# Graph attention and normalised graph convolution, each with residual layer norm

A Trainium2 kernel in raw Bass, and a series of changes to it. Each change is traced through the code, then its result is given.

The kernel builds fp8 copies of the adjacency in `adjT` and its symmetrised form in `S8`, then runs sixteen attention heads over eight PSUM banks `pb[0]` to `pb[7]`, one bank per group of two row blocks. For each head the scalar engine and DVE write a comparison mask into one of two `masks` slots, GpSimd writes fp16 high and low parts into one of two `vals` slots, and PE multiplies them. The scalar engine copies out the low parts in `lows`, DVE adds them to the high parts in `take`, and GpSimd normalises in `finish`. After the heads come the output projection, ELU, layer norm, two products with `S8` and `adjT`, and a second layer norm. All ordering between engines is by counted semaphores such as `group_done`, `masked`, `vals_ok`, `banks_free`, `r_free` and `fin`.

## The reference

~~~python
import numpy as np
import jax
import jax.numpy as jnp
def _softmax(x, axis=-1):
    return jax.nn.softmax(x, axis=axis)
def _gelu(x):
    return jax.nn.gelu(x, approximate=True)
def _silu(x):
    return jax.nn.silu(x)
def _sigmoid(x):
    return jax.nn.sigmoid(x)
def _layernorm(x, axis=-1, eps=1e-05):
    m = jnp.mean(x, axis=axis, keepdims=True)
    v = jnp.var(x, axis=axis, keepdims=True)
    return (x - m) / jnp.sqrt(v + eps)
def _scatter_add(tgt, idx, src, axis=0):
    return tgt.at[idx].add(src)
def _segment_sum(src, seg, n):
    return jax.ops.segment_sum(src, seg, n)
kernel_name = 'mk_adj_resnorm_d2_adj_r2_a782b7'
def setup_inputs(seed: int=0):
    np.random.seed(seed)
    _w = jnp.asarray
    def _rec_inputs():
        import jax
        import jax.numpy as jnp
        _gk = jax.random.key(seed)
        x = -0.0002928 + 1 * jax.random.normal(jax.random.fold_in(_gk, 1), (2048, 512), jnp.float32)
        _a = jax.random.bernoulli(jax.random.fold_in(_gk, 2), 0.00390625, (2048, 2048))
        _af = _a.astype(jnp.float32)
        adj = _af
        return (x, adj)
    x, adj = _rec_inputs()
    def _L0_gnn_setup():
        import jax, jax.numpy as jnp
        import numpy as np
        N = 2048
        D_IN = 512
        H = 16
        DH = D_IN // H
        ALPHA = 0.2
        MASK_VAL = -65500.0
        key = jax.random.key(seed)
        ks = jax.random.split(key, 7)
        x = jax.random.normal(ks[0], (N, D_IN), dtype=jnp.float32)
        adj = jax.random.randint(ks[1], (N, N), 0, 2).astype(jnp.float32)
        s = 1.0 / np.sqrt(D_IN)
        W_seq = jax.random.normal(ks[2], (D_IN, D_IN), dtype=jnp.float32) * s
        a1 = jax.random.normal(ks[3], (DH,), dtype=jnp.float32) / np.sqrt(DH)
        a2 = jax.random.normal(ks[4], (DH,), dtype=jnp.float32) / np.sqrt(DH)
        W_out = jax.random.normal(ks[5], (D_IN, D_IN), dtype=jnp.float32) * s
        b_out = jax.random.normal(ks[6], (D_IN,), dtype=jnp.float32) * 0.01
        return {'x': x, 'adj': adj, 'W_seq': W_seq, 'a1': a1, 'a2': a2, 'W_out': W_out, 'b_out': b_out}
    _L0_gnn_all = _L0_gnn_setup()
    _L0_gnn_in = {k: v for k, v in _L0_gnn_all.items() if k in ('W_seq', 'a1', 'a2', 'W_out', 'b_out')}
    del _L0_gnn_all
    def _L1_gnn_setup():
        import jax, jax.numpy as jnp
        import numpy as np
        N = 4096
        D = 512
        def adjacent_mat(adj):
            adj = adj + jnp.eye(adj.shape[0], dtype=adj.dtype)
            deg = jnp.sum(adj, axis=1)
            dinv = jnp.where(deg > 0, deg ** (-0.5), 0.0).astype(adj.dtype)
            return dinv[:, None] * adj * dinv[None, :]
        key = jax.random.key(seed)
        k1, k2 = jax.random.split(key)
        x = jax.random.normal(k1, (N, D), dtype=jnp.float32)
        Coefficient2 = 1e-08 * jnp.ones((N, N), dtype=jnp.float32)
        A = jax.random.uniform(k2, (N, N), dtype=jnp.float32)
        return {'x': x, 'Coefficient2': Coefficient2, 'A': A}
    _L1_gnn_all = _L1_gnn_setup()
    _L1_gnn_in = {k: v for k, v in _L1_gnn_all.items() if k in ()}
    del _L1_gnn_all
    return {'x': x, 'adj': adj, 'L0_gnn_W_seq': _L0_gnn_in['W_seq'], 'L0_gnn_a1': _L0_gnn_in['a1'], 'L0_gnn_a2': _L0_gnn_in['a2'], 'L0_gnn_W_out': _L0_gnn_in['W_out'], 'L0_gnn_b_out': _L0_gnn_in['b_out']}
def reference(x, adj, L0_gnn_W_seq, L0_gnn_a1, L0_gnn_a2, L0_gnn_W_out, L0_gnn_b_out):
    import jax
    import jax.numpy as jnp
    def _L0_gnn_ref(x, adj, W_seq, a1, a2, W_out, b_out):
        import jax, jax.numpy as jnp
        import numpy as np
        N = 2048
        D_IN = 512
        H = 16
        DH = D_IN // H
        ALPHA = 0.2
        MASK_VAL = -65500.0
        seq = (x @ W_seq).reshape(N, H, DH)
        score1 = jnp.einsum('nhd,d->hn', seq, a1)
        score2 = jnp.einsum('nhd,d->hn', seq, a2)
        scores = score1[:, :, None] + score2[:, None, :]
        scores = jax.nn.leaky_relu(scores, negative_slope=ALPHA)
        scores = scores + (1.0 - adj)[None, :, :] * MASK_VAL
        attn = jax.nn.softmax(scores, axis=-1)
        hidden = jnp.einsum('hij,jhd->ihd', attn, seq).reshape(N, D_IN)
        hidden = hidden @ W_out + b_out
        return jax.nn.elu(hidden)
    def _L1_gnn_ref(x, Coefficient2, A):
        import jax, jax.numpy as jnp
        import numpy as np
        N = 4096
        D = 512
        def adjacent_mat(adj):
            adj = adj + jnp.eye(adj.shape[0], dtype=adj.dtype)
            deg = jnp.sum(adj, axis=1)
            dinv = jnp.where(deg > 0, deg ** (-0.5), 0.0).astype(adj.dtype)
            return dinv[:, None] * adj * dinv[None, :]
        A_c = jax.lax.stop_gradient(A)
        adj = adjacent_mat((A_c + A_c.T) * 0.5)
        y = Coefficient2 @ adj
        y = y @ x
        return y
    x = _layernorm(x + _L0_gnn_ref(x, adj, L0_gnn_W_seq, L0_gnn_a1, L0_gnn_a2, L0_gnn_W_out, L0_gnn_b_out), axis=-1)
    x = _layernorm(x + _L1_gnn_ref(x, adj, adj), axis=-1)
    return x
_drawn_inputs = setup_inputs
def setup_inputs(seed=0):
    import zlib
    import numpy as np
    out = dict(_drawn_inputs(seed))
    spreads = {}
    factors = {}
    for name, (base, spread) in spreads.items():
        noise = np.random.default_rng([zlib.crc32(name.encode()), seed]).standard_normal(out[name].shape)
        drawn = base * np.exp(spread * noise) if base else spread * noise
        out[name] = jnp.asarray(drawn.astype(out[name].dtype))
    for name, factor in factors.items():
        out[name] = (out[name] * factor).astype(out[name].dtype)
    return out
~~~

## The kernel

This version passes the check below.

~~~python
import concourse.bass as bass
from concourse import mybir
from contextlib import ExitStack
N, D, H = 2048, 512, 16
P = 128
NB = N // P
KB = D // P
DH = D // H
C = DH + 1
CH = 512
IPB = 2
NG = NB // IPB
VC = 2 * C
GC = 2 * VC
NACT = 9
NDVE = NB - NACT
LOW = 2.0 ** 11
VSCALE = 64.0
EPS = 1e-5
ALPHA = 0.2
fp32 = mybir.dt.float32
fp16 = mybir.dt.float16
fp8 = mybir.dt.float8e4
u8 = mybir.dt.uint8
i8 = mybir.dt.int8
u32 = mybir.dt.uint32
ALU = mybir.AluOpType
ACT = mybir.ActivationFunctionType
AX = mybir.AxisListType
ONE8 = 56.0
def build(nc, x, adj, w_seq, a1, a2, w_out, b_out, out):
    ctx = ExitStack()
    with ctx:
        def sb(name, shape, dt):
            return ctx.enter_context(nc.sbuf_tensor(name, shape, dt))
        def sem(name):
            return ctx.enter_context(nc.semaphore(name))
        K = 1024
        adjT = sb("adjT", [P, NB, N], u8)
        S8 = sb("S8", [P, NB, N], u8)
        big = sb("big", [P, 64 * K], u8)
        seq = sb("seq", [P, NB, H, C], fp32)
        rows = sb("rows", [P, 2, N], fp32)
        vals = sb("vals", [P, 2, NB, 3 * VC], fp16)
        R = sb("R", [P, NB, 2, C], fp32)
        Nm = sb("Nm", [P, NB, C], fp32)
        Wt = sb("Wt", [P, NB, C], fp32)
        bias = sb("bias", [P, D], fp32)
        up = sb("up", [P, NB, H], fp32)
        bcol = sb("bcol", [P, NB, H], fp32)
        negb = sb("negb", [P, NB, H], fp32)
        vv = sb("vv", [P, 2, NB, H], fp32)
        ident = sb("ident", [P, P], fp32)
        ident8 = sb("ident8", [P, P], fp8)
        low = sb("low", [P, 2, IPB, 2, C], fp32)
        recip = sb("recip", [P, NB], fp32)
        cneg1 = sb("cneg1", [P, NB], fp32)
        chalf = sb("chalf", [P, NB], fp32)
        cfac = sb("cfac", [P, 3], fp32)
        bmax = sb("bmax", [P, H], fp32)
        bmaxp = sb("bmaxp", [P, H], fp32)
        rsum = sb("rsum", [P, NB], fp32)
        empty = sb("empty", [P, NB], fp32)
        full = sb("full", [P, NB], fp32)
        degp = sb("degp", [P, NB, 4], fp32)
        deg = sb("deg", [P, NB], fp32)
        dinv = sb("dinv", [P, NB], fp32)
        stats = sb("stats", [P, 2, 6], fp32)
        mv = sb("mv", [P, 4, 2], fp32)
        rstd = sb("rstd", [P, 4], fp32)
        G8 = big[:, 0:32 * K].rearrange("p (b n) -> p b n", b=NB)
        stage = big[:, 32 * K:48 * K].bitcast(fp32).rearrange("p (s n) -> p s n", s=2)
        adjm = big[:, 48 * K:52 * K].rearrange("p (s n) -> p s n", s=2)
        xs = big[:, 52 * K:56 * K].bitcast(fp32).rearrange("p (s n) -> p s n", s=2)
        xT = big[:, 56 * K:60 * K].bitcast(fp32).rearrange("p (s k n) -> p s k n", s=2, k=KB)
        wab = big[:, 60 * K:60 * K + 512].bitcast(fp32).rearrange("p (k n) -> p k n", k=KB)
        a12 = big[:, 61 * K:61 * K + 256].bitcast(fp32).rearrange("p (s n) -> p s n", s=2)
        W = vals[:, :, :, :].rearrange("p s b c -> p (s b c)")[:, 0:4 * K].bitcast(fp32)\
            .rearrange("p (k n) -> p k n", k=KB)
        wtmp = rows[:, 0, :].rearrange("p (k n) -> p k n", k=KB)
        arow = rows[0:H, 1, :]
        masks = big[:, :].rearrange("p (s b n) -> p s b n", s=2, b=NB)
        z16 = big[:, 0:32 * K].bitcast(fp16).rearrange("p (b s n) -> p b s n", b=NB, s=2)
        r16 = big[:, 32 * K:64 * K].bitcast(fp16).rearrange("p (b s n) -> p b s n", b=NB, s=2)
        WO = big[:, 32 * K:40 * K].bitcast(fp32).rearrange("p (k n) -> p k n", k=KB)
        rf = rows[:, :, :].rearrange("p s n -> p (s n)")
        t1 = rf[:, 0:2048].rearrange("p (s n) -> p s n", s=4)
        t2 = rf[:, 2048:3072].rearrange("p (s n) -> p s n", s=2)
        t3 = rf[:, 3072:4096].rearrange("p (s n) -> p s n", s=2)
        vf = vals[:, :, :, :].rearrange("p s b c -> p (s b c)")[:, 0:6 * K].bitcast(fp32)
        hT = vf[:, 0:1024].rearrange("p (s k n) -> p s k n", s=2, k=KB)
        xres = vf[:, 1024:2048].rearrange("p (s n) -> p s n", s=2)
        o_sb = vf[:, 2048:3072].rearrange("p (s n) -> p s n", s=2)
        hid = seq[:, :, :, :].rearrange("p b h c -> p b (h c)")[:, :, 0:D]
        x1 = hid
        pb = [ctx.enter_context(nc.psum_tensor(f"pb{k}", [P, CH], fp32)) for k in range(8)]
        a_dram = nc.dram_tensor("a_rows", (H, N), fp32, kind="Internal").ap()
        w_in = sem("w_in")
        bias_in = sem("bias_in")
        x_in = [sem(f"x_in{k}") for k in range(2)]
        adj_in = [sem(f"adj_in{k}") for k in range(2)]
        consts = sem("consts")
        ones_in = sem("ones_in")
        wmul = sem("wmul")
        wab_ok = sem("wab_ok")
        x_turned = sem("x_turned")
        xT_ok = sem("xT_ok")
        seq_mm = sem("seq_mm")
        seq_ok = sem("seq_ok")
        ab_ok = sem("ab_ok")
        g_ok = sem("g_ok")
        g_done = sem("g_done")
        emp = sem("emp")
        adjm_ok = sem("adjm_ok")
        adj_turned = sem("adj_turned")
        adjT_act = sem("adjT_act")
        adjT_dve = sem("adjT_dve")
        s_turned = sem("s_turned")
        s_ok = sem("s_ok")
        arow_mm = sem("arow_mm")
        arow_ok = sem("arow_ok")
        arow_out = sem("arow_out")
        prep = sem("prep")
        bmax_p = sem("bmax_p")
        bmax_ok = sem("bmax_ok")
        e_in = sem("e_in")
        e_ok = sem("e_ok")
        scal_ok = sem("scal_ok")
        rows_in = [sem(f"rows_in{k}") for k in range(2)]
        act_masked = sem("act_masked")
        dve_cmp = sem("dve_cmp")
        masked = sem("masked")
        built = sem("built")
        vals_ok = sem("vals_ok")
        group_done = sem("group_done")
        low_ok = sem("low_ok")
        banks_free = sem("banks_free")
        r_free = sem("r_free")
        fin = sem("fin")
        deg_r = sem("deg_r")
        deg_ok = sem("deg_ok")
        wo_in = sem("wo_in")
        h_turned = sem("h_turned")
        hT_ok = sem("hT_ok")
        o_mm = sem("o_mm")
        xres_in = [sem(f"xres_in{k}") for k in range(2)]
        t_ok = sem("t_ok")
        m_ok = sem("m_ok")
        ex_ok = sem("ex_ok")
        elu_ok = sem("elu_ok")
        res_ok = sem("res_ok")
        st_ok = sem("st_ok")
        mv_ok = sem("mv_ok")
        var_ok = sem("var_ok")
        rstd_ok = sem("rstd_ok")
        x1_ok = sem("x1_ok")
        hi_ok = sem("hi_ok")
        lo32_ok = sem("lo32_ok")
        part_ok = sem("part_ok")
        p2_mm = sem("p2_mm")
        p2_low = sem("p2_low")
        p2_sum = sem("p2_sum")
        p2_y = sem("p2_y")
        o_ok = sem("o_ok")
        out_done = [sem(f"out_done{k}") for k in range(2)]
        block = ctx.enter_context(nc.Block())
        adj_v = adj.rearrange("(b p) n -> b p n", p=P)
        x_v = x.rearrange("(b p) n -> b p n", p=P)
        out_v = out.rearrange("(b p) n -> b p n", p=P)
        @block.sync
        def _(sp):
            sp.dma_start(W, w_seq.rearrange("(k p) n -> p k n", p=P)).then_inc(w_in, 16)
            sp.dma_start(a12[:, 0, :], a1.rearrange("(o d) -> o d", o=1).broadcast_to((P, DH))).then_inc(w_in, 16)
            sp.dma_start(a12[:, 1, :], a2.rearrange("(o d) -> o d", o=1).broadcast_to((P, DH))).then_inc(w_in, 16)
            sp.dma_start(bias[:, :], b_out.rearrange("(o d) -> o d", o=1).broadcast_to((P, D))).then_inc(bias_in, 16)
            for b in range(NB):
                if b >= 2:
                    sp.wait_ge(x_turned, b - 1)
                sp.dma_start(xs[:, b % 2, :], x_v[b]).then_inc(x_in[b % 2], 16)
                if b >= 2:
                    sp.wait_ge(g_ok, b - 1)
                    sp.wait_ge(adjm_ok, b - 1)
                sp.dma_start(stage[:, b % 2, :], adj_v[b]).then_inc(adj_in[b % 2], 16)
            sp.wait_ge(arow_ok, 4)
            sp.dma_start(a_dram, arow).then_inc(arow_out, 16)
            sp.wait_ge(arow_out, 16)
            for h in range(2):
                sp.dma_start(rows[:, h, :], a_dram[h:h + 1, :].broadcast_to((P, N))).then_inc(rows_in[h], 16)
            with sp.Fori(0, (H - 2) // 2) as hp:
                for k in range(2):
                    h = hp * 2 + k
                    sp.wait_ge(masked, hp * (2 * NB) + NB * (k + 1))
                    sp.dma_start(rows[:, k, :], a_dram[bass.ds(h + 2, 1), :].broadcast_to((P, N)))\
                      .then_inc(rows_in[k], 16)
            sp.wait_ge(group_done, NG * H)
            sp.dma_start(WO, w_out.rearrange("(k p) n -> p k n", p=P)).then_inc(wo_in, 16)
            sp.wait_ge(group_done, NG * (H + 1))
            for b in range(NB):
                if b >= 2:
                    sp.wait_ge(res_ok, b - 1)
                sp.dma_start(xres[:, b % 2, :], x_v[b]).then_inc(xres_in[b % 2], 16)
            for b in range(NB):
                sp.wait_ge(o_ok, b + 1)
                sp.dma_start(out_v[b], o_sb[:, b % 2, :]).then_inc(out_done[b % 2], 16)
            for k in range(2):
                sp.wait_ge(out_done[k], 16 * NB // 2)
        @block.gpsimd
        def _(pool):
            pool.memset(ident[:, :], 0.0).then_inc(consts, 1)
            pool.memset(cneg1[:, :], -1.0).then_inc(consts, 1)
            for k, value in enumerate((1.0, LOW, -1.0)):
                pool.memset(cfac[:, k:k + 1], value).then_inc(consts, 1)
            pool.memset(chalf[:, :], -0.5).then_inc(consts, 1)
            pool.wait_ge(consts, 1)
            pool.affine_select(out=ident[:, :], in_=ident[:, :], compare_op=ALU.not_equal, fill=1.0,
                               base=0, pattern=[[-1, P]], channel_multiplier=1).then_inc(consts, 1)
            pool.wait_ge(bmax_p, 1)
            pool.partition_all_reduce(bmax[:, :], bmaxp[:, :], P, bass.bass_isa.ReduceOp.max).then_inc(bmax_ok, 1)
            def factor(k, columns):
                return cfac[:, k:k + 1].unsqueeze(1).broadcast_to((P, NB, columns))
            def build(h, before, done):
                pool.wait_ge(group_done, done)
                n = before
                out_slot = vals[:, build.slot, :, :]
                for kind in range(2):
                    c0 = 0 if kind == 0 else 2 * VC
                    if kind == 1:
                        pool.wait_ge(built, n)
                    pool.tensor_tensor(Wt[:, :, :], seq[:, :, bass.ds(h, 1), :],
                                       vv[:, kind, :, bass.ds(h, 1)].broadcast_to((P, NB, C)),
                                       ALU.mult).then_inc(built, 1)
                    pool.wait_ge(built, n + 1)
                    pool.tensor_tensor(out_slot[:, :, c0:c0 + C], Wt[:, :, :], factor(0, C),
                                       ALU.mult).then_inc(built, 1)
                    pool.wait_ge(built, n + 2)
                    pool.tensor_tensor(Wt[:, :, :], Wt[:, :, :], out_slot[:, :, c0:c0 + C],
                                       ALU.subtract).then_inc(built, 1)
                    pool.wait_ge(built, n + 3)
                    pool.tensor_tensor(out_slot[:, :, c0 + C:c0 + VC], Wt[:, :, :], factor(1, C),
                                       ALU.mult).then_inc(built, 1)
                    n = n + 4
                pool.wait_ge(built, n)
                pool.tensor_tensor(out_slot[:, :, VC:2 * VC], out_slot[:, :, 2 * VC:3 * VC], factor(2, VC),
                                   ALU.mult).then_inc(vals_ok, 1)
            def finish(h, groups, before):
                pool.wait_ge(banks_free, groups)
                pool.tensor_tensor(R[:, :, 1, :], R[:, :, 1, :],
                                   up[:, :, bass.ds(h, 1)].broadcast_to((P, NB, C)), ALU.mult).then_inc(fin, 1)
                pool.wait_ge(fin, before + 1)
                pool.tensor_tensor(Nm[:, :, :], R[:, :, 0, :], R[:, :, 1, :], ALU.add).then_inc(r_free, 1)
                pool.wait_ge(r_free, finish.r)
                pool.tensor_tensor(recip[:, :], Nm[:, :, DH], cneg1[:, :], ALU.pow).then_inc(fin, 1)
                pool.wait_ge(fin, before + 2)
                pool.tensor_tensor(hid[:, :, bass.ds(h * DH, DH)], Nm[:, :, 0:DH],
                                   recip[:, :].unsqueeze(2).broadcast_to((P, NB, DH)), ALU.mult).then_inc(fin, 1)
            pool.sem_inc(r_free, 1)
            pool.wait_ge(seq_ok, NB)
            pool.wait_ge(ones_in, 1)
            pool.wait_ge(scal_ok, 1)
            pool.wait_ge(consts, 7)
            build.slot = 0
            build(0, 0, NG)
            with pool.Fori(0, H // 2 - 1) as hp:
                for k in range(2):
                    build.slot = (k + 1) % 2
                    pool.wait_ge(vals_ok, hp * 2 + (k + 1))
                    build(hp * 2 + (k + 1), hp * 16 + 8 * (k + 1), hp * (2 * NG) + NG * (k + 1))
                    finish.r = hp * 2 + (k + 2)
                    finish(hp * 2 + k, hp * (2 * NG) + (8 + NG * (k + 1)), hp * 6 + 3 * k)
            for h in (H - 2, H - 1):
                if h == H - 2:
                    build.slot = 1
                    pool.wait_ge(vals_ok, H - 1)
                    build(H - 1, 8 * (H - 1), NG * (H - 1))
                finish.r = h + 2
                finish(h, 8 + NG * (h + 1), 3 * h)
            pool.wait_ge(deg_r, 1)
            pool.tensor_tensor(dinv[:, :], deg[:, :], chalf[:, :], ALU.pow).then_inc(deg_ok, 1)
            for n in range(2 * NB):
                s = n % 4
                pool.wait_ge(mv_ok, n + 1)
                pool.tensor_scalar(rstd[:, s:s + 1], mv[:, s, 1:2], 1.0, EPS, ALU.mult, ALU.add).then_inc(var_ok, 1)
                pool.wait_ge(var_ok, n + 1)
                pool.tensor_tensor(rstd[:, s:s + 1], rstd[:, s:s + 1], chalf[:, 0:1], ALU.pow).then_inc(rstd_ok, 1)
        @block.scalar
        def _(act):
            for b in range(NB):
                act.wait_ge(adj_in[b % 2], 16 * (b // 2 + 1))
                act.activation(G8[:, b, :].bitcast(fp8), stage[:, b % 2, :], ACT.Copy, scale=0.5,
                               accum_out=rsum[:, b:b + 1], saturate=False).then_inc(g_ok, 1)
                act.wait_ge(x_turned, b + 1)
                if b >= 2:
                    act.wait_ge(seq_mm, b - 1)
                act.activation(xT[:, b % 2, :, :], pb[0][:, :].rearrange("p (k n) -> p k n", k=KB),
                               ACT.Copy).then_inc(xT_ok, 1)
                act.wait_ge(seq_mm, b + 1)
                act.activation(seq[:, b, :, 0:DH], pb[1][:, :].rearrange("p (h d) -> p h d", h=H),
                               ACT.Copy).then_inc(seq_ok, 1)
                for c in (0, 2):
                    act.wait_ge(adj_turned, 4 * b + c + 1)
                    act.activation(adjT[:, 4 * c:4 * c + 4, b * P:(b + 1) * P].bitcast(fp8),
                                   pb[4 + c][:, :].rearrange("p (j n) -> p j n", j=4),
                                   ACT.Copy, saturate=False).then_inc(adjT_act, 1)
            for c in range(4):
                act.wait_ge(arow_mm, c + 1)
                act.activation(arow[:, c * CH:(c + 1) * CH], pb[c][0:H, :], ACT.Copy).then_inc(arow_ok, 1)
            act.wait_ge(e_in, 1)
            act.activation(vv[:, 0, :, :], bcol[:, :, :], ACT.Exp).then_inc(e_ok, 1)
            act.activation(vv[:, 1, :, :], bcol[:, :, :], ACT.Exp, scale=ALPHA).then_inc(e_ok, 1)
            act.activation(up[:, :, :], Wt[:, :, 0:H], ACT.Exp, scale=ALPHA - 1.0).then_inc(e_ok, 1)
            def compare(slot, t, h):
                act.activation(masks[:, slot, t, :].bitcast(i8), rows[:, 1 - slot, :], ACT.Sign,
                               bias=negb[:, t, bass.ds(h, 1)], scale=-1.0).then_inc(act_masked, 1)
            def lows(n, g):
                act.wait_ge(group_done, n + (NG + 1))
                act.wait_ge(banks_free, n + 7)
                act.activation(low[:, g % 2], pb[g][:, 0:IPB * GC].rearrange(
                    "p (i k s c) -> p i k s c", i=IPB, k=2, s=2)[:, :, :, 1, :], ACT.Copy,
                    scale=1.0 / LOW).then_inc(low_ok, 1)
            act.wait_ge(s_ok, 4 * NB)
            act.wait_ge(rows_in[0], 16)
            for t in range(NACT):
                compare(1, t, 0)
            def head(h, n, k, next_rows, last):
                if not last:
                    act.wait_ge(rows_in[(k + 1) % 2], next_rows)
                    act.wait_ge(group_done, n + NG)
                for t in range(NACT):
                    if not last:
                        compare(k, t, h + 1)
                    if t >= 1:
                        lows(n + (t - 1), t - 1)
            with act.Fori(0, H // 2 - 1) as hp:
                head(hp * 2, hp * (2 * NG), 0, hp * 16 + 16, False)
                head(hp * 2 + 1, hp * (2 * NG) + NG, 1, hp * 16 + 32, False)
            head(H - 2, NG * (H - 2), 0, 16 * (H // 2), False)
            head(H - 1, NG * (H - 1), 1, 0, True)
            def turn(b):
                act.wait_ge(h_turned, b + 1)
                if b >= 2:
                    act.wait_ge(o_mm, b - 1)
                act.activation(hT[:, b % 2, :, :], pb[b % 2][:, :].rearrange("p (k n) -> p k n", k=KB),
                               ACT.Copy).then_inc(hT_ok, 1)
            def expo(b):
                act.wait_ge(m_ok, b + 1)
                act.activation(t2[:, b % 2, :], t2[:, b % 2, :], ACT.Exp).then_inc(ex_ok, 1)
            def lowpart(n, dst):
                act.wait_ge(lo32_ok, n + 1)
                act.activation(dst, t3[:, n % 2, :], ACT.Copy, scale=LOW).then_inc(part_ok, 1)
            act.wait_ge(fin, 3 * H)
            turn(0)
            for b in range(NB + 2):
                if b + 1 < NB:
                    turn(b + 1)
                if b < NB:
                    expo(b)
                if b >= 2:
                    lowpart(b - 2, z16[:, b - 2, 1, :])
            def lowsum(n):
                act.wait_ge(p2_mm, n + 1)
                if n >= 2:
                    act.wait_ge(p2_sum, n - 1)
                act.activation(t2[:, n % 2, :], pb[2 * (n % 4) + 1][:, :], ACT.Copy, scale=1.0 / LOW)\
                   .then_inc(p2_low, 1)
            for b in range(NB):
                lowsum(b)
                lowpart(NB + b, r16[:, b, 1, :])
            for b in range(NB):
                lowsum(NB + b)
        @block.vector
        def _(dve):
            dve.memset(seq[:, :, :, DH:C], 1.0).then_inc(ones_in, 1)
            dve.wait_ge(consts, 7)
            dve.tensor_copy(ident8[:, :], ident[:, :], saturate=False).then_inc(consts, 1)
            dve.wait_ge(w_in, 48)
            for s in range(2):
                if s:
                    dve.wait_ge(wab_ok, 1)
                dve.tensor_tensor(wtmp.rearrange("p k (h d) -> p (k h) d", d=DH),
                                  W.rearrange("p k (h d) -> p (k h) d", d=DH),
                                  a12[:, s, :].unsqueeze(1).broadcast_to((P, KB * H, DH)),
                                  ALU.mult).then_inc(wmul, 1)
                dve.wait_ge(wmul, s + 1)
                dve.tensor_reduce(wab[:, :, s * H:(s + 1) * H],
                                  wtmp.rearrange("p k (h d) -> p k h d", d=DH),
                                  axis=AX.X, op=ALU.add).then_inc(wab_ok, 1)
            for b in range(NB):
                dve.wait_ge(g_ok, b + 1)
                dve.tensor_scalar(empty[:, b:b + 1], rsum[:, b:b + 1], 0.0, None, ALU.is_equal).then_inc(emp, 1)
                dve.wait_ge(consts, 8)
                dve.scalar_tensor_tensor(G8[:, b, b * P:(b + 1) * P].bitcast(fp8), ident[:, :], 0.5,
                                         G8[:, b, b * P:(b + 1) * P].bitcast(fp8),
                                         ALU.mult, ALU.add, saturate=False).then_inc(g_done, 1)
                dve.wait_ge(emp, b + 1)
                if b >= 2:
                    dve.wait_ge(adj_turned, 4 * (b - 1))
                dve.tensor_scalar(adjm[:, b % 2, :].bitcast(fp8), stage[:, b % 2, :], empty[:, b:b + 1],
                                  None, ALU.add, saturate=False).then_inc(adjm_ok, 1)
                dve.wait_ge(seq_mm, b + 1)
                dve.tensor_copy(up[:, b, :], pb[2][:, 0:H]).then_inc(ab_ok, 1)
                dve.tensor_copy(bcol[:, b, :], pb[2][:, H:2 * H]).then_inc(ab_ok, 1)
                for c in (1, 3):
                    dve.wait_ge(adj_turned, 4 * b + c + 1)
                    dve.tensor_copy(adjT[:, 4 * c:4 * c + 4, b * P:(b + 1) * P].bitcast(fp8),
                                    pb[4 + c][:, :].rearrange("p (j n) -> p j n", j=4),
                                    saturate=False).then_inc(adjT_dve, 1)
            dve.tensor_scalar(full[:, :], empty[:, :], -1.0, 1.0, ALU.mult, ALU.add).then_inc(prep, 1)
            dve.wait_ge(ab_ok, 2 * NB)
            dve.tensor_reduce(bmaxp[:, :], bcol[:, :, :].rearrange("p b h -> p h b"), axis=AX.X,
                              op=ALU.max).then_inc(bmax_p, 1)
            dve.tensor_scalar(negb[:, :, :], bcol[:, :, :], -1.0, None, ALU.mult).then_inc(prep, 1)
            dve.wait_ge(bmax_ok, 1)
            bm = bmax[:, :].unsqueeze(1).broadcast_to((P, NB, H))
            dve.wait_ge(prep, 2)
            dve.tensor_tensor(bcol[:, :, :], bcol[:, :, :], bm, ALU.subtract).then_inc(prep, 1)
            dve.tensor_tensor(Wt[:, :, 0:H], up[:, :, :], bm, ALU.add).then_inc(prep, 1)
            dve.wait_ge(arow_mm, 4)
            dve.wait_ge(prep, 4)
            dve.tensor_scalar(Wt[:, :, 0:H], Wt[:, :, 0:H], 0.0, None, ALU.max).then_inc(e_in, 1)
            dve.wait_ge(e_ok, 3)
            dve.tensor_scalar(vv[:, :, :, :], vv[:, :, :, :], VSCALE, None, ALU.mult).then_inc(scal_ok, 1)
            for b in range(NB):
                for c in range(4):
                    n = 4 * b + c
                    dve.wait_ge(s_turned, n + 1)
                    dve.scalar_tensor_tensor(S8[:, b, c * CH:(c + 1) * CH].bitcast(fp8), pb[4 + c][:, :], 1.0,
                                             G8[:, b, c * CH:(c + 1) * CH].bitcast(fp8), ALU.mult, ALU.add,
                                             accum_out=degp[:, b, c:c + 1], saturate=False).then_inc(s_ok, 1)
            dve.wait_ge(s_ok, 4 * NB)
            dve.tensor_reduce(deg[:, :], degp[:, :, :], axis=AX.X, op=ALU.add).then_inc(deg_r, 1)
            dve.sem_inc(banks_free, 8)
            def own_compare(slot, t, h):
                dve.tensor_scalar(masks[:, slot, t, :], rows[:, 1 - slot, :], negb[:, t, bass.ds(h, 1)],
                                  ONE8, ALU.is_gt, ALU.mult).then_inc(dve_cmp, 1)
            def cut(slot, t):
                m = masks[:, slot, t, :].bitcast(u32)
                dve.tensor_tensor(m, m, adjT[:, t, :].bitcast(u32), ALU.bitwise_and).then_inc(masked, 1)
            def slot_step(slot, s, h, acts, cmps):
                if s < NDVE:
                    own_compare(slot, NACT + s, h)
                dve.wait_ge(act_masked, acts + (s + 1))
                cut(slot, s)
                if s < NDVE:
                    dve.wait_ge(dve_cmp, cmps + (s + 1))
                    cut(slot, NACT + s)
            def take(n, g, head_no):
                if g == 0:
                    dve.wait_ge(r_free, head_no)
                dve.wait_ge(low_ok, n + 1)
                hi = pb[g][:, 0:IPB * GC].rearrange("p (i k s c) -> p i k s c", i=IPB, k=2, s=2)[:, :, :, 0, :]
                dve.tensor_tensor(R[:, IPB * g:IPB * (g + 1), :, :], hi, low[:, g % 2], ALU.add)\
                   .then_inc(banks_free, 1)
            dve.wait_ge(adjT_act, 2 * NB)
            dve.wait_ge(adjT_dve, 2 * NB)
            dve.wait_ge(rows_in[0], 16)
            for s in range(NACT):
                slot_step(1, s, 0, 0, 0)
            def head(h, hn, n, k, next_rows, acts, cmps, last):
                if not last:
                    dve.wait_ge(rows_in[(k + 1) % 2], next_rows)
                    dve.wait_ge(group_done, n + NG)
                for s in range(NACT):
                    if not last:
                        slot_step(k, s, h + 1, acts, cmps)
                    if s >= 1:
                        take(n + (s - 1), s - 1, hn)
            with dve.Fori(0, H // 2 - 1) as hp:
                head(hp * 2, hp * 2 + 1, hp * (2 * NG), 0, hp * 16 + 16,
                     hp * (2 * NACT) + NACT, hp * (2 * NDVE) + NDVE, False)
                head(hp * 2 + 1, hp * 2 + 2, hp * (2 * NG) + NG, 1, hp * 16 + 32,
                     hp * (2 * NACT) + 2 * NACT, hp * (2 * NDVE) + 2 * NDVE, False)
            head(H - 2, H - 1, NG * (H - 2), 0, 16 * (H // 2), NACT * (H - 1), NDVE * (H - 1), False)
            head(H - 1, H, NG * (H - 1), 1, 0, 0, 0, True)
            def lin(b):
                dve.wait_ge(o_mm, b + 1)
                dve.tensor_tensor(t1[:, b % 4, :], pb[2 + b % 2][:, :], bias[:, :], ALU.add).then_inc(t_ok, 1)
                dve.wait_ge(t_ok, b + 1)
                if b >= 2:
                    dve.wait_ge(elu_ok, b - 1)
                dve.tensor_scalar(t2[:, b % 2, :], t1[:, b % 4, :], 0.0, None, ALU.min).then_inc(m_ok, 1)
            def stat(n, src):
                dve.wait_ge(mv_ok, n)
                dve.bn_stats(stats[:, n % 2, :], src).then_inc(st_ok, 1)
                dve.wait_ge(st_ok, n + 1)
                if n >= 4:
                    dve.wait_ge(rstd_ok, n - 3)
                dve.bn_aggr(mv[:, n % 4, :], stats[:, n % 2, :]).then_inc(mv_ok, 1)
            def elu(b):
                t = t1[:, b % 4, :]
                dve.wait_ge(ex_ok, b + 1)
                dve.scalar_tensor_tensor(t, t, 0.0, t2[:, b % 2, :], ALU.max, ALU.add).then_inc(elu_ok, 1)
                dve.wait_ge(elu_ok, b + 1)
                dve.wait_ge(xres_in[b % 2], 16 * (b // 2 + 1))
                dve.scalar_tensor_tensor(t, t, -1.0, xres[:, b % 2, :], ALU.add, ALU.add).then_inc(res_ok, 1)
                dve.wait_ge(res_ok, b + 1)
                stat(b, t)
            def parts(n, src, scal, dst):
                dve.tensor_scalar(dst, src, scal, None, ALU.mult).then_inc(hi_ok, 1)
                dve.wait_ge(hi_ok, n + 1)
                if n >= 2:
                    dve.wait_ge(part_ok, n - 1)
                dve.scalar_tensor_tensor(t3[:, n % 2, :], src, scal, dst, ALU.mult, ALU.subtract)\
                   .then_inc(lo32_ok, 1)
            def norm(b):
                dve.wait_ge(rstd_ok, b + 1)
                dve.tensor_scalar(x1[:, b, :], t1[:, b % 4, :], mv[:, b % 4, 0:1], rstd[:, b % 4:b % 4 + 1],
                                  ALU.subtract, ALU.mult).then_inc(x1_ok, 1)
                dve.wait_ge(x1_ok, b + 1)
                parts(b, x1[:, b, :], dinv[:, b:b + 1], z16[:, b, 0, :])
            dve.wait_ge(bias_in, 16)
            dve.wait_ge(deg_ok, 1)
            dve.wait_ge(prep, 4)
            for b in range(NB + 2):
                if b < NB:
                    lin(b)
                if 1 <= b <= NB:
                    elu(b - 1)
                if b >= 2:
                    norm(b - 2)
            def total(n):
                dve.wait_ge(p2_low, n + 1)
                dve.tensor_tensor(t1[:, n % 4, :], pb[2 * (n % 4)][:, :], t2[:, n % 2, :], ALU.add)\
                   .then_inc(p2_sum, 1)
                dve.wait_ge(p2_sum, n + 1)
            for b in range(NB):
                total(b)
                parts(NB + b, t1[:, b % 4, :], dinv[:, b:b + 1], r16[:, b, 0, :])
            def scale_out(b):
                n = NB + b
                dve.wait_ge(rstd_ok, n + 1)
                if b >= 2:
                    dve.wait_ge(out_done[b % 2], 16 * (b // 2))
                dve.tensor_scalar(o_sb[:, b % 2, :], t1[:, n % 4, :], mv[:, n % 4, 0:1],
                                  rstd[:, n % 4:n % 4 + 1], ALU.subtract, ALU.mult).then_inc(o_ok, 1)
            for b in range(NB):
                total(NB + b)
                t = t1[:, (NB + b) % 4, :]
                dve.scalar_tensor_tensor(t, t, full[:, b:b + 1], x1[:, b, :], ALU.mult, ALU.add).then_inc(p2_y, 1)
                dve.wait_ge(p2_y, b + 1)
                stat(NB + b, t)
                if b >= 1:
                    scale_out(b - 1)
            scale_out(NB - 1)
        @block.tensor
        def _(pe):
            i8m = ident8[:, :]
            pe.sem_inc(group_done, NG)
            pe.wait_ge(consts, 8)
            pe.wait_ge(w_in, 48)
            pe.wait_ge(wab_ok, 2)
            def turn_x(b):
                pe.wait_ge(x_in[b % 2], 16 * (b // 2 + 1))
                if b >= 1:
                    pe.wait_ge(xT_ok, b)
                for k in range(KB):
                    last = pe.transpose(pb[0][:, k * P:(k + 1) * P], xs[:, b % 2, k * P:(k + 1) * P], ident[:, :])
                last.then_inc(x_turned, 1)
            turn_x(0)
            for b in range(NB):
                pe.wait_ge(xT_ok, b + 1)
                if b >= 1:
                    pe.wait_ge(seq_ok, b)
                    pe.wait_ge(ab_ok, 2 * b)
                for k in range(KB):
                    pe.matmul(pb[1][:, :], xT[:, b % 2, k, :], W[:, k, :], start=(k == 0), stop=(k == KB - 1))
                for k in range(KB):
                    last = pe.matmul(pb[2][:, 0:2 * H], xT[:, b % 2, k, :], wab[:, k, :],
                                     start=(k == 0), stop=(k == KB - 1))
                last.then_inc(seq_mm, 1)
                if b + 1 < NB:
                    turn_x(b + 1)
                pe.wait_ge(adjm_ok, b + 1)
                for c in range(4):
                    if b >= 1:
                        pe.wait_ge(adjT_act if c % 2 == 0 else adjT_dve, 2 * (b - 1) + c // 2 + 1)
                    for j in range(4):
                        jb = 4 * c + j
                        last = pe.matmul(pb[4 + c][:, j * P:(j + 1) * P],
                                         adjm[:, b % 2, jb * P:(jb + 1) * P].bitcast(fp8), i8m,
                                         start=(j == 0), stop=(j == 3), skip_group_check=True)
                    last.then_inc(adj_turned, 1)
            pe.wait_ge(seq_ok, NB)
            pe.wait_ge(ab_ok, 2 * NB)
            for c in range(4):
                for j in range(4):
                    last = pe.matmul(pb[c][0:H, j * P:(j + 1) * P], up[:, 4 * c + j, :], ident[:, :],
                                     start=(j == 0), stop=(j == 3), skip_group_check=True)
                last.then_inc(arow_mm, 1)
            pe.wait_ge(g_done, NB)
            pe.wait_ge(adjT_act, 2 * NB)
            pe.wait_ge(adjT_dve, 2 * NB)
            for b in range(NB):
                for c in range(4):
                    n = 4 * b + c
                    if n >= 4:
                        pe.wait_ge(s_ok, n - 3)
                    for j in range(4):
                        last = pe.matmul(pb[4 + c][:, j * P:(j + 1) * P],
                                         G8[:, 4 * c + j, b * P:(b + 1) * P].bitcast(fp8), i8m,
                                         start=(j == 0), stop=(j == 3), skip_group_check=True)
                    last.then_inc(s_turned, 1)
            def gate(bank, k):
                pe.matmul(bank[:, 0:1], vals[:, k, 0, 0:P], vals[:, k, 0, 0:1], start=True, stop=True)
            def head(n, k, hn, tiles):
                slot = 1 - k
                pe.wait_ge(vals_ok, hn)
                pe.wait_ge(masked, tiles)
                for g in range(NG):
                    pe.wait_ge(banks_free, n + (g + 1))
                    gate(pb[g], k)
                    for i in range(IPB):
                        ib = IPB * g + i
                        o = pb[g][:, i * GC:(i + 1) * GC]
                        for jb in range(NB):
                            pe.matmul(o, masks[:, slot, jb, ib * P:(ib + 1) * P].bitcast(fp8),
                                      vals[:, k, jb, 0:GC], start=(jb == 0), stop=False)
                        for jb in range(NB):
                            last = pe.matmul(o[:, VC:GC], adjT[:, jb, ib * P:(ib + 1) * P].bitcast(fp8),
                                             vals[:, k, jb, GC:GC + VC], start=False, stop=(jb == NB - 1))
                    last.then_inc(group_done, 1)
            pe.wait_ge(arow_ok, 4)
            with pe.Fori(0, H // 2) as hp:
                head(hp * (2 * NG), 0, hp * 2 + 1, hp * (2 * NB) + NB)
                head(hp * (2 * NG) + NG, 1, hp * 2 + 2, hp * (2 * NB) + 2 * NB)
            pe.wait_ge(wo_in, 16)
            pe.wait_ge(fin, 3 * H)
            def turn_h(b):
                if b >= 2:
                    pe.wait_ge(hT_ok, b - 1)
                for k in range(KB):
                    last = pe.transpose(pb[b % 2][:, k * P:(k + 1) * P], hid[:, b, k * P:(k + 1) * P], ident[:, :])
                last.then_inc(h_turned, 1)
            turn_h(0)
            for b in range(NB):
                if b + 1 < NB:
                    turn_h(b + 1)
                pe.wait_ge(hT_ok, b + 1)
                if b >= 2:
                    pe.wait_ge(t_ok, b - 1)
                for k in range(KB):
                    last = pe.matmul(pb[2 + b % 2][:, :], hT[:, b % 2, k, :], WO[:, k, :],
                                     start=(k == 0), stop=(k == KB - 1))
                last.then_inc(o_mm, 1)
            def product(n, left, right, ready):
                b = n % NB
                for s in range(2):
                    for jb in range(NB):
                        if n % NB == 0 and s == 0:
                            pe.wait_ge(part_ok, ready + jb + 1)
                        last = pe.matmul(pb[2 * (n % 4) + s][:, :], left[:, jb, b * P:(b + 1) * P].bitcast(fp8),
                                         right[:, jb, s, :], start=(jb == 0), stop=(jb == NB - 1))
                last.then_inc(p2_mm, 1)
            pe.wait_ge(t_ok, NB)
            for n in range(NB):
                if n >= 4:
                    pe.wait_ge(p2_sum, n - 3)
                product(n, S8, z16, 0)
            for n in range(NB, 2 * NB):
                pe.wait_ge(p2_sum, n - 3)
                product(n, adjT, r16, NB)
_INS = ["x", "adj", "L0_gnn_W_seq", "L0_gnn_a1", "L0_gnn_a2", "L0_gnn_W_out", "L0_gnn_b_out"]
def kernel(**inputs):
    import numpy as _np
    import concourse.bacc as _bacc
    from concourse import mybir as _mybir
    from concourse.bass_utils import run_bass_kernel_spmd as _run
    nc = _bacc.Bacc("TRN2", target_bir_lowering=False, num_devices=1)
    arrays, args = {}, []
    for name in _INS:
        a = _np.ascontiguousarray(inputs[name])
        arrays[f"in_{name}"] = a
        args.append(nc.dram_tensor(f"in_{name}", a.shape, _mybir.dt.from_np(a.dtype), kind="ExternalInput").ap())
    out = nc.dram_tensor("out_0", (N, D), fp32, kind="ExternalOutput").ap()
    build(nc, *args, out)
    r = _run(nc, [arrays], core_ids=[0])
    return r.results[0]["out_0"]
~~~

## The check

Each version is built for the chip and then run in the instruction-level simulator with its race detector on. The run must end, and the outputs must be finite and agree with the reference within bounds. A version can fail by a data race (a PSUM bank conflict among them), a semaphore race, a deadlock, NaN or inf, wrong values, a read of memory that it has not written, or a refusal by the build. The simulator fills memory that was never written with NaN and refuses most reads of bytes that still belong to an earlier tile.

## Change 1, to the kernel above

~~~diff
--- before.py
+++ after.py
@@ -137,6 +137,7 @@
         banks_free = sem("banks_free")
         r_free = sem("r_free")
         fin = sem("fin")
+        hid_ok = sem("hid_ok")
         deg_r = sem("deg_r")
         deg_ok = sem("deg_ok")
         wo_in = sem("wo_in")
@@ -192,9 +193,9 @@
                     sp.wait_ge(masked, hp * (2 * NB) + NB * (k + 1))
                     sp.dma_start(rows[:, k, :], a_dram[bass.ds(h + 2, 1), :].broadcast_to((P, N)))\
                       .then_inc(rows_in[k], 16)
+            sp.wait_ge(group_done, NG * (H - 1))
+            sp.dma_start(WO, w_out.rearrange("(k p) n -> p k n", p=P)).then_inc(wo_in, 16)
             sp.wait_ge(group_done, NG * H)
-            sp.dma_start(WO, w_out.rearrange("(k p) n -> p k n", p=P)).then_inc(wo_in, 16)
-            sp.wait_ge(group_done, NG * (H + 1))
             for b in range(NB):
                 if b >= 2:
                     sp.wait_ge(res_ok, b - 1)
@@ -252,28 +253,29 @@
                 pool.tensor_tensor(recip[:, :], Nm[:, :, DH], cneg1[:, :], ALU.pow).then_inc(fin, 1)
                 pool.wait_ge(fin, before + 2)
                 pool.tensor_tensor(hid[:, :, bass.ds(h * DH, DH)], Nm[:, :, 0:DH],
-                                   recip[:, :].unsqueeze(2).broadcast_to((P, NB, DH)), ALU.mult).then_inc(fin, 1)
+                                   recip[:, :].unsqueeze(2).broadcast_to((P, NB, DH)), ALU.mult).then_inc(hid_ok, 1)
             pool.sem_inc(r_free, 1)
             pool.wait_ge(seq_ok, NB)
             pool.wait_ge(ones_in, 1)
             pool.wait_ge(scal_ok, 1)
             pool.wait_ge(consts, 7)
             build.slot = 0
-            build(0, 0, NG)
+            build(0, 0, 0)
             with pool.Fori(0, H // 2 - 1) as hp:
                 for k in range(2):
                     build.slot = (k + 1) % 2
                     pool.wait_ge(vals_ok, hp * 2 + (k + 1))
-                    build(hp * 2 + (k + 1), hp * 16 + 8 * (k + 1), hp * (2 * NG) + NG * (k + 1))
+                    pool.wait_ge(hid_ok, hp * 2 + k)
+                    build(hp * 2 + (k + 1), hp * 16 + 8 * (k + 1), hp * (2 * NG) + NG * k)
                     finish.r = hp * 2 + (k + 2)
-                    finish(hp * 2 + k, hp * (2 * NG) + (8 + NG * (k + 1)), hp * 6 + 3 * k)
+                    finish(hp * 2 + k, hp * (2 * NG) + (8 + NG * (k + 1)), hp * 4 + 2 * k)
             for h in (H - 2, H - 1):
                 if h == H - 2:
                     build.slot = 1
                     pool.wait_ge(vals_ok, H - 1)
-                    build(H - 1, 8 * (H - 1), NG * (H - 1))
+                    build(H - 1, 8 * (H - 1), NG * (H - 2))
                 finish.r = h + 2
-                finish(h, 8 + NG * (h + 1), 3 * h)
+                finish(h, 8 + NG * (h + 1), 2 * h)
             pool.wait_ge(deg_r, 1)
             pool.tensor_tensor(dinv[:, :], deg[:, :], chalf[:, :], ALU.pow).then_inc(deg_ok, 1)
             for n in range(2 * NB):
@@ -312,7 +314,7 @@
                 act.activation(masks[:, slot, t, :].bitcast(i8), rows[:, 1 - slot, :], ACT.Sign,
                                bias=negb[:, t, bass.ds(h, 1)], scale=-1.0).then_inc(act_masked, 1)
             def lows(n, g):
-                act.wait_ge(group_done, n + (NG + 1))
+                act.wait_ge(group_done, n + 1)
                 act.wait_ge(banks_free, n + 7)
                 act.activation(low[:, g % 2], pb[g][:, 0:IPB * GC].rearrange(
                     "p (i k s c) -> p i k s c", i=IPB, k=2, s=2)[:, :, :, 1, :], ACT.Copy,
@@ -324,7 +326,7 @@
             def head(h, n, k, next_rows, last):
                 if not last:
                     act.wait_ge(rows_in[(k + 1) % 2], next_rows)
-                    act.wait_ge(group_done, n + NG)
+                    act.wait_ge(group_done, n)
                 for t in range(NACT):
                     if not last:
                         compare(k, t, h + 1)
@@ -347,7 +349,7 @@
             def lowpart(n, dst):
                 act.wait_ge(lo32_ok, n + 1)
                 act.activation(dst, t3[:, n % 2, :], ACT.Copy, scale=LOW).then_inc(part_ok, 1)
-            act.wait_ge(fin, 3 * H)
+            act.wait_ge(hid_ok, H)
             turn(0)
             for b in range(NB + 2):
                 if b + 1 < NB:
@@ -544,7 +546,6 @@
         @block.tensor
         def _(pe):
             i8m = ident8[:, :]
-            pe.sem_inc(group_done, NG)
             pe.wait_ge(consts, 8)
             pe.wait_ge(w_in, 48)
             pe.wait_ge(wab_ok, 2)
@@ -623,7 +624,7 @@
                 head(hp * (2 * NG), 0, hp * 2 + 1, hp * (2 * NB) + NB)
                 head(hp * (2 * NG) + NG, 1, hp * 2 + 2, hp * (2 * NB) + 2 * NB)
             pe.wait_ge(wo_in, 16)
-            pe.wait_ge(fin, 3 * H)
+            pe.wait_ge(hid_ok, H)
             def turn_h(b):
                 if b >= 2:
                     pe.wait_ge(hT_ok, b - 1)
~~~

The change removes the initial `NG` from `group_done`, rebases most of its waits, and moves the third `fin` increment of `finish` to a new semaphore `hid_ok`. Two things are to be checked: whether the DVE `head`'s unedited wait `n + NG` on `group_done` can be met without that head's own work, and whether every `finish` rewrites `Nm` and `recip` only after the previous `hid` product.

PE now adds 8 to `group_done` per head from zero, so `dve.wait_ge(group_done, n + NG)` with n = 8h asks for all of head h. PE's head h needs `masked` at 16(h+1), filled by DVE's head h-1 or, for head 0, before the heads. It needs `vals_ok` at h+1, from a `build` queued behind `finish(h-2)`. It needs `banks_free` up to 8h+8, which is the initial 8 plus the 8h takes of earlier heads. Nothing there comes from DVE's own head h, so the wait is met.

`finish` adds two to `fin`, and `before` is 2h. The `Nm` add therefore waits for 2h+1, which needs this head's own `R` product. That product stands behind the previous `hid` product on the Pool queue. The Trainium skill's page "GPSIMD Engine Reference" says a core starts the next instruction after finishing its share, and an instruction completes when all eight cores are done. The previous `hid` product has then read `Nm` and `recip`, in heads 14 and 15 too, and `recip` is rewritten later still.

Verdict: it passes the check.

Result: the version passed the check.

## Change 2, on top of change 1

~~~diff
--- before.py
+++ after.py
@@ -231,18 +231,18 @@
                                        vv[:, kind, :, bass.ds(h, 1)].broadcast_to((P, NB, C)),
                                        ALU.mult).then_inc(built, 1)
                     pool.wait_ge(built, n + 1)
-                    pool.tensor_tensor(out_slot[:, :, c0:c0 + C], Wt[:, :, :], factor(0, C),
-                                       ALU.mult).then_inc(built, 1)
+                    pool.tensor_scalar(out_slot[:, :, c0:c0 + C], Wt[:, :, :], 1.0, 1.0,
+                                       ALU.mult, ALU.mult).then_inc(built, 1)
                     pool.wait_ge(built, n + 2)
                     pool.tensor_tensor(Wt[:, :, :], Wt[:, :, :], out_slot[:, :, c0:c0 + C],
                                        ALU.subtract).then_inc(built, 1)
                     pool.wait_ge(built, n + 3)
-                    pool.tensor_tensor(out_slot[:, :, c0 + C:c0 + VC], Wt[:, :, :], factor(1, C),
-                                       ALU.mult).then_inc(built, 1)
+                    pool.tensor_scalar(out_slot[:, :, c0 + C:c0 + VC], Wt[:, :, :], LOW, 1.0,
+                                       ALU.mult, ALU.mult).then_inc(built, 1)
                     n = n + 4
                 pool.wait_ge(built, n)
-                pool.tensor_tensor(out_slot[:, :, VC:2 * VC], out_slot[:, :, 2 * VC:3 * VC], factor(2, VC),
-                                   ALU.mult).then_inc(vals_ok, 1)
+                pool.tensor_scalar(out_slot[:, :, VC:2 * VC], out_slot[:, :, 2 * VC:3 * VC], -1.0, 1.0,
+                                   ALU.mult, ALU.mult).then_inc(vals_ok, 1)
             def finish(h, groups, before):
                 pool.wait_ge(banks_free, groups)
                 pool.tensor_tensor(R[:, :, 1, :], R[:, :, 1, :],
@@ -460,7 +460,7 @@
             def head(h, hn, n, k, next_rows, acts, cmps, last):
                 if not last:
                     dve.wait_ge(rows_in[(k + 1) % 2], next_rows)
-                    dve.wait_ge(group_done, n + NG)
+                    dve.wait_ge(group_done, n)
                 for s in range(NACT):
                     if not last:
                         slot_step(k, s, h + 1, acts, cmps)
~~~

The change replaces three GpSimd `tensor_tensor` products with `cfac` by `tensor_scalar` products with immediates, and lowers the DVE `head`'s `group_done` wait to `n`. Two things are to be checked: whether the `tensor_scalar` forms leave the same high, low and negated parts in `vals`, and whether `group_done` at `n` means that PE has finished with the `masks` slot the DVE rewrites.

`cfac` held 1.0, 2048 and -1.0. The new forms multiply by the same immediates and then by 1.0, in fp32, and write the same `out_slot` columns. Multiplying by 1.0, by -1.0 or by a power of two is exact here, so the only rounding is the one to fp16, as with the products they replace. `build` still adds four to `built` per kind and one to `vals_ok`, so its waits keep their counts and the parts in `vals` are unchanged.

In head h the DVE fills `masks` slot h % 2 for head h+1. PE's head uses `slot = 1 - k`, so the previous reader of that slot is head h-1. `group_done` starts at zero in the version this starts from and gains 8 per head, so n = 8h means heads 0 to h-1. Each increment sits on a group's last matmul, and the Trainium skill's page "TensorE: Matmul & The Clock Gate" has matmuls complete in program order. PE is through with the slot. For head 0 the slot held `G8`, whose readers are covered by `dve.wait_ge(s_ok, 4 * NB)`. `take` keeps its order after PE through `low_ok`, since `lows` waits for the close of this head's own group.

Verdict: it passes the check.

Result: the version passed the check.

## Change 3, on top of change 1

~~~diff
--- before.py
+++ after.py
@@ -460,7 +460,7 @@
             def head(h, hn, n, k, next_rows, acts, cmps, last):
                 if not last:
                     dve.wait_ge(rows_in[(k + 1) % 2], next_rows)
-                    dve.wait_ge(group_done, n + NG)
+                    dve.wait_ge(group_done, n)
                 for s in range(NACT):
                     if not last:
                         slot_step(k, s, h + 1, acts, cmps)
~~~

The change lowers the `group_done` threshold at the top of the DVE `head` from `n + NG` to `n`. Two things are to be checked: whether `group_done` at `n` means that PE has read the last of the `masks` slot that `own_compare` and `cut` rewrite, and whether `take` still reads each `pb[g]` only after its group is complete, through `low_ok`.

PE's head h reads `masks` slot `1 - k`, with k = h % 2. DVE's head h writes slot k for head h+1, so the slot was last read by PE's head h-1. `group_done` gains 8 per head from zero, and its increments ride on the last matmul of each group, which complete in program order on PE. At n = 8h the matmuls of heads 0 to h-1 are finished. `own_compare` and `cut` then rewrite a slot PE has left, and the scalar engine's compares into it stand behind the same threshold. In head 0 the threshold is 0, and the slot's former contents, `G8`, are covered by `dve.wait_ge(s_ok, 4 * NB)`.

`take` for group g waits for `low_ok` at 8h+g+1. `lows` adds one per group in order, and its activation for that group waits for `group_done` at 8h+g+1, which is this very group's close. So `take` follows the last matmul in `pb[g]`. PE reopens that bank in head h+1 at `banks_free` 8(h+1)+g+1, and the initial 8 make this count include the same `take`.

Verdict: it passes the check.

Result: the version passed the check.

## Change 4, on top of change 3

~~~diff
--- before.py
+++ after.py
@@ -273,9 +273,9 @@
                 if h == H - 2:
                     build.slot = 1
                     pool.wait_ge(vals_ok, H - 1)
-                    build(H - 1, 8 * (H - 1), NG * (H - 2))
+                    build(H - 1, 8 * (H - 1), NG * (H - 1))
                 finish.r = h + 2
-                finish(h, 8 + NG * (h + 1), 2 * h)
+                finish(h, 8 + NG * (h + 1), 3 * h)
             pool.wait_ge(deg_r, 1)
             pool.tensor_tensor(dinv[:, :], deg[:, :], chalf[:, :], ALU.pow).then_inc(deg_ok, 1)
             for n in range(2 * NB):
~~~

The change raises the `group_done` threshold of the last `build` to `NG * (H - 1)` and passes `3 * h` instead of `2 * h` as `before` to the last two `finish` calls. Two things are to be checked: whether PE can finish head `H - 2` without the `vals` of that `build`, and whether `fin` reaches the values that `finish` derives from `before`.

The last `build` now waits for `group_done` at `NG * (H - 1)` = 120, all of heads 0 to 14. PE's head 14 needs `vals_ok` at 15, from `build` calls 0 to 14. It needs `masked` at 240, from DVE's head 13, and `banks_free` up to 120, the initial 8 plus the 112 takes of heads 0 to 13. It does not use the `vals` of head 15, so 120 is reached and this `build` runs.

`finish` adds two to `fin` per head, so after the fourteen heads of the loop `fin` is 28. `finish(14)` gets `before` = 42. Its `R` product raises `fin` to 29, and then `pool.wait_ge(fin, before + 1)` asks for 43. The next `fin` increment, on the `recip` power, stands behind that wait on Pool itself.

The `Nm` add is behind it too, so `r_free` stays at 15 and DVE's first `take` of head 15 waits for 16. `banks_free` stays at 128, and the scalar engine's `lows` for group 2 waits for 129. PE finishes head 15 and waits for `hid_ok` 16, which stands at 14. The circle is closed.

Verdict: it deadlocks.

Result: the version deadlocked.

~~~text
DeadlockException: Deadlock detected!
simulate(): machine quiescent with 53 timeline(s) still parked — deadlock:
  core 0 I-1079: parked on SemWait { wait: SyncWait { sync_type: semaphore, id: 142, ant_name: Some("banks_free"), wait_mode: sem_ge_imm, wait_value: Some(129), wait_reg: None }, receive_overhead_ns: 8 }
  core 0 I-1081: parked on DeviceAcquire { device: Engine { engine: Activation, component: WAIT_STAGE }, role: OTHER, parts: DeviceParts { mask: 65535, mode: 0 } }
  core 0 I-172: parked on SemWait { wait: SyncWait { sync_type: semaphore, id: 158, ant_name: Some("res_ok"), wait_mode: sem_ge_imm, wait_value: Some(1), wait_reg: None }, receive_overhead_ns: 0 }
[cut]
~~~

## Change 5, on top of change 2

~~~diff
--- before.py
+++ after.py
@@ -56,7 +56,6 @@
         recip = sb("recip", [P, NB], fp32)
         cneg1 = sb("cneg1", [P, NB], fp32)
         chalf = sb("chalf", [P, NB], fp32)
-        cfac = sb("cfac", [P, 3], fp32)
         bmax = sb("bmax", [P, H], fp32)
         bmaxp = sb("bmaxp", [P, H], fp32)
         rsum = sb("rsum", [P, NB], fp32)
@@ -190,6 +189,7 @@
             with sp.Fori(0, (H - 2) // 2) as hp:
                 for k in range(2):
                     h = hp * 2 + k
+                    sp.wait_ge(act_masked, hp * (2 * NACT) + NACT * (k + 1))
                     sp.wait_ge(masked, hp * (2 * NB) + NB * (k + 1))
                     sp.dma_start(rows[:, k, :], a_dram[bass.ds(h + 2, 1), :].broadcast_to((P, N)))\
                       .then_inc(rows_in[k], 16)
@@ -209,16 +209,13 @@
         def _(pool):
             pool.memset(ident[:, :], 0.0).then_inc(consts, 1)
             pool.memset(cneg1[:, :], -1.0).then_inc(consts, 1)
-            for k, value in enumerate((1.0, LOW, -1.0)):
-                pool.memset(cfac[:, k:k + 1], value).then_inc(consts, 1)
             pool.memset(chalf[:, :], -0.5).then_inc(consts, 1)
             pool.wait_ge(consts, 1)
             pool.affine_select(out=ident[:, :], in_=ident[:, :], compare_op=ALU.not_equal, fill=1.0,
                                base=0, pattern=[[-1, P]], channel_multiplier=1).then_inc(consts, 1)
             pool.wait_ge(bmax_p, 1)
             pool.partition_all_reduce(bmax[:, :], bmaxp[:, :], P, bass.bass_isa.ReduceOp.max).then_inc(bmax_ok, 1)
-            def factor(k, columns):
-                return cfac[:, k:k + 1].unsqueeze(1).broadcast_to((P, NB, columns))
+            steps = 7
             def build(h, before, done):
                 pool.wait_ge(group_done, done)
                 n = before
@@ -258,7 +255,7 @@
             pool.wait_ge(seq_ok, NB)
             pool.wait_ge(ones_in, 1)
             pool.wait_ge(scal_ok, 1)
-            pool.wait_ge(consts, 7)
+            pool.wait_ge(consts, 4)
             build.slot = 0
             build(0, 0, 0)
             with pool.Fori(0, H // 2 - 1) as hp:
@@ -372,7 +369,7 @@
         @block.vector
         def _(dve):
             dve.memset(seq[:, :, :, DH:C], 1.0).then_inc(ones_in, 1)
-            dve.wait_ge(consts, 7)
+            dve.wait_ge(consts, 4)
             dve.tensor_copy(ident8[:, :], ident[:, :], saturate=False).then_inc(consts, 1)
             dve.wait_ge(w_in, 48)
             for s in range(2):
@@ -389,7 +386,7 @@
             for b in range(NB):
                 dve.wait_ge(g_ok, b + 1)
                 dve.tensor_scalar(empty[:, b:b + 1], rsum[:, b:b + 1], 0.0, None, ALU.is_equal).then_inc(emp, 1)
-                dve.wait_ge(consts, 8)
+                dve.wait_ge(consts, 5)
                 dve.scalar_tensor_tensor(G8[:, b, b * P:(b + 1) * P].bitcast(fp8), ident[:, :], 0.5,
                                          G8[:, b, b * P:(b + 1) * P].bitcast(fp8),
                                          ALU.mult, ALU.add, saturate=False).then_inc(g_done, 1)
@@ -546,7 +543,7 @@
         @block.tensor
         def _(pe):
             i8m = ident8[:, :]
-            pe.wait_ge(consts, 8)
+            pe.wait_ge(consts, 5)
             pe.wait_ge(w_in, 48)
             pe.wait_ge(wab_ok, 2)
             def turn_x(b):
~~~

The change deletes `cfac`, its memsets and `factor`, lowers the `consts` thresholds of 7 and 8 by three, and adds an `act_masked` wait before each reload of `rows`. Two things are to be checked: whether every `consts` wait still equals the increments that precede the data it guards, and whether the new `act_masked` threshold is reachable and matches the compares that read `rows[:, k, :]`.

Pool's `consts` increments are now the memsets of `ident`, `cneg1` and `chalf` and the `affine_select`, four in all. The DVE's `ident8` copy adds the fifth and is itself behind `dve.wait_ge(consts, 4)`. So 4 means all four Pool writes, which covers `ident` for the copy and `cneg1` and `chalf` for Pool's later powers. The DVE's diagonal update of `G8` and PE's opening wait ask for 5, which includes `ident8`. `build` in the version this starts from uses immediates, so `cfac` and `factor` have no reader.

SP's new threshold is 9(h+1) with h = `hp * 2 + k` from 0 to 13. The scalar engine makes `NACT` = 9 compares per head, and those for head h read `rows[:, 1 - slot, :]` with slot (h-1) % 2, that is `rows[:, k, :]`. The count is therefore exactly the compares up to head h. The following `masked` wait, 16(h+1), already needs them, because `cut(slot, s)` waits for `act_masked` up to 9(h+1). The new wait is thus reachable wherever `masked` was, and the DVE's seven own compares stay covered by `masked`.

Verdict: it passes the check.

Result: the version passed the check.
